# A change to a kernel

A Trainium2 kernel in Tile for eight cores. Each change is traced through the code before it is run; then its result is given, and at the end why.

## The inputs

From the reference program:

~~~python
kernel_name = 'mk_xattn_seq_d2_seqx_r2_835238'
~~~

The reference program's inputs, by name, type and shape, before any split over the cores:

~~~text
x: bfloat16 [2, 2048, 512]
ctx_1024: bfloat16 [2, 77, 512]
L0_xattn_sa_wq: bfloat16 [512, 512]
L0_xattn_sa_wk: bfloat16 [512, 512]
L0_xattn_sa_wv: bfloat16 [512, 512]
L0_xattn_sa_wo: bfloat16 [512, 512]
L0_xattn_ca_wq: bfloat16 [512, 512]
L0_xattn_ca_wk: bfloat16 [512, 512]
L0_xattn_ca_wv: bfloat16 [512, 512]
L0_xattn_ca_wo: bfloat16 [512, 512]
L0_xattn_g_sa: bfloat16 [512]
L0_xattn_b_sa: bfloat16 [512]
L0_xattn_g_qca: bfloat16 [512]
L0_xattn_b_qca: bfloat16 [512]
L0_xattn_g_kca: bfloat16 [512]
L0_xattn_b_kca: bfloat16 [512]
L0_xattn_g_vca: bfloat16 [512]
L0_xattn_b_vca: bfloat16 [512]
L0_xattn_g_out: bfloat16 [512]
L0_xattn_b_out: bfloat16 [512]
L0_xattn_ffn_w1: bfloat16 [2048, 512]
L0_xattn_ffn_b1: bfloat16 [2048]
L0_xattn_ffn_w2: bfloat16 [512, 2048]
L0_xattn_ffn_b2: bfloat16 [512]
L1_xattn_W_qkv: bfloat16 [1536, 512]
L1_xattn_b_qkv: bfloat16 [1536]
L1_xattn_W_o: bfloat16 [512, 512]
L1_xattn_b_o: bfloat16 [512]
L1_xattn_ln_gamma: bfloat16 [512]
L1_xattn_ln_beta: bfloat16 [512]
~~~

## The kernel

This version passes the check below. Parts that the changes do not touch are left out, as marked.

~~~python
import math
import concourse.bass as bass
import concourse.tile as tile
from concourse import mybir
from concourse.masks import make_identity
BF = mybir.dt.bfloat16
F32 = mybir.dt.float32
HF = mybir.dt.float16
I32 = mybir.dt.int32
ACTF = mybir.ActivationFunctionType
ALU = mybir.AluOpType
ENG = mybir.EngineType
ALL = ("core_a", "core_b", "hbm")
SCALE = 1.0 / math.sqrt(32.0)
SHIFT_SA = 60.0
SHIFT_CA = 45.0
SHIFT_L1 = 0.0
EPS = 1e-5
NK = 77
R_MIN = math.exp(-75.0)
R_MAX = math.exp(62.0)
def input_shard_spec():
    d = {"x": (None, ALL, None)}
    for n in ("sa_wo", "ca_wq", "ca_wk", "ca_wv", "ca_wo", "ffn_w1", "ffn_w2"):
        d["L0_xattn_" + n] = (ALL, None)
    d["L1_xattn_W_o"] = (ALL, None)
    return d
def kernel(tc, ins, outs):
# ... lines 29 to 33 left out
    with ExitStack() as es:
        cst = es.enter_context(tc.tile_pool(name="cst", bufs=1))
        pst_stack = ExitStack()
        pst = pst_stack.enter_context(tc.tile_pool(name="pst", bufs=8, space=bass.MemoryType.PSUM))
        _n = [0]
        def C(shape, dt, name):
            return cst.tile(shape, dt, name=name)
        def S(shape, dt, name):
            return stp.tile(shape, dt, name=name)
        def bank():
            _n[0] += 1
            return pst.tile([128, 512], F32, name=f"bk{_n[0]}", tag="bk")
        def slot():
            _n[0] += 1
            return ps.tile([128, 1024], F32, name=f"sc{_n[0]}", tag="sc")
        def tlslot():
            _n[0] += 1
            return ptl.tile([128, 512], F32, name=f"tl{_n[0]}", tag="tl")
        def accslot():
            _n[0] += 1
            return pacc.tile([128, 512], F32, name=f"acc{_n[0]}", tag="acc")
        w_names = ["so", "cq", "co", "lq", "lo"]
        W = {n: C([128, 4, 512], HF, "W" + n) for n in w_names}
        W1 = C([128, 4, 2048], HF, "W1")
        W2 = C([128, 16, 512], HF, "W2")
        KV = [C([128, 8, 520], HF, f"KV{h}") for h in range(4)]
        KD = [nc.dram_tensor(f"kvd{h}", [128, 8, 520], HF) for h in range(4)]
        KCD = [nc.dram_tensor(f"kcd{l}", [8, 64, 2 * NK], HF) for l in range(2)]
        vca = [C([NK, 8, 2, 2, 33], HF, f"vca{l}") for l in range(2)]
        KE = [nc.dram_tensor(f"kve{h}", [128, 8, 520], HF) for h in range(4)]
        YF = [nc.dram_tensor(f"yf{i}", [8, 128, 512], BF) for i in range(4)]
        FL = C([1, 8, 64], F32, "FL")
        YD = [nc.dram_tensor(f"yd{i}", [8, 128, 512], BF) for i in range(3)]
        YS = [C([128, 8, 256], BF, f"YS{i}") for i in range(2)]
# ... lines 68 to 71 left out
        NS = 26
        cc = es.enter_context(
            tc.collective(replica_groups=[list(range(8))], shared_outs=shared, sems=NS)
        )
        sem_i = [0]
        def allgather(pairs):
            s = cc.sems[sem_i[0]]
            sem_i[0] += 1
            tot = 0
            for dst, src, pat in pairs:
                tot += cc.remote_dma_broadcast_einops(dst, src, remote_sem=s, repeat=pat)
            cc.wait_inc(s, tot, acquire=[d for d, _, _ in pairs])
        stp2 = es.enter_context(tc.tile_pool(name="stp2", bufs=1))
        st_stack = ExitStack()
        stp = st_stack.enter_context(tc.tile_pool(name="stp", bufs=1))
        es.enter_context(tc.manual_schedule())
        def P2(shape, dt, name):
            return stp2.tile(shape, dt, name=name)
        q0 = C([128, 4, 512], HF, "q0")
        xt = S([128, 4, 512], BF, "xt")
        x = ins["x"]
        def load_x(b):
            nc.sync.dma_start(
                out=xt[:, 2 * b : 2 * b + 2, :], in_=x[b, :, :].rearrange("(t p) d -> p t d", p=128)
            )
        raw = {n: S([128, 4, 512], BF, "raw" + n) for n in ("sk", "sv", "sq")}
        def load_raw(n):
            nc.sync.dma_start(out=raw[n][:], in_=L0("sa_w" + n[1])[:, :].rearrange("(j p) d -> p j d", p=128))
# ... lines 100 to 109 left out
        ident = C([128, 128], BF, "ident")
        make_identity(nc, ident[:])
        identh = C([128, 128], HF, "identh")
# ... lines 113 to 115 left out
        KVs = [stp2.tile([128, 4, 520], HF, name=f"KVs{b}", tag=f"KVs{b}") for b in range(2)]
# ... lines 117 to 122 left out
        def bcast(pool, n, src, parts=128):
            t = pool.tile([parts, 512], BF, name="bc" + n)
            nc.sync.dma_start(out=t[:], in_=src.partition_broadcast(parts))
            return t
        def rstd(dst, var):
            nc.gpsimd.tensor_scalar(out=dst, in0=var, scalar1=EPS, scalar2=None, op0=ALU.add)
            nc.gpsimd.tensor_tensor(out=dst, in0=dst, in1=mhalf[0 : dst.shape[0], 0 : dst.shape[1]], op=ALU.pow)
        def psbf(t, n, dt=BF):
            return t[:].bitcast(dt)[:, 0:n]
        pwarm = bank()
        for i in range(10):
            nc.tensor.matmul(pwarm[:], lhsT=q0[:, 0, 0:128], rhs=zero, start=True, stop=True)
        gbsa = stp2.tile([128, 2, 512], BF, name="gbsa", tag="gz")
        for i, n in enumerate(("g_sa", "b_sa")):
            nc.sync.dma_start(out=gbsa[:, i, :], in_=L0(n)[:].partition_broadcast(128))
        ctx = P2([NK, 2, 512], BF, "ctx")
        nc.sync.dma_start(out=ctx[:], in_=ins["ctx_1024"].rearrange("b p d -> p b d"))
        off = 8
        PC = {}
# ... lines 142 to 150 left out
        nprow2 = off
        stk = {}
        PAIRS = [("ck", "cv"), ("so", "cq"), ("co", "lo"), ("lk", "lv"), ("lq", None)]
        LOFF = {"lq": 0, "lk": 512, "lv": 1024}
        pid = nc.sync.partition_id()
        for pr in PAIRS:
# ... lines 157 to 180 left out
        QT = C([128, 2, 4, 256], HF, "QT")
        Wt = {n: S([128, 4, 512], HF, "Wt" + n) for n in ("sk", "sv", "sq")}
        pcol1 = S([128, 8], F32, "pcol1")
        def trans_w(n):
            for g in range(2):
                p = bank()
                pv = psbf(p, 1024).rearrange("p (c o) -> p c o", c=2)
                for c in range(2):
                    for j in range(4):
                        nc.tensor.transpose(
                            pv[:, c, j * 128 : (j + 1) * 128],
                            raw[n][:, j, (2 * g + c) * 128 : (2 * g + c + 1) * 128], ident[:],
                        )
                evac("act" if g == 0 else "dve", Wt[n][:, 2 * g : 2 * g + 2, :], pv)
        def evac(eng, o, i):
            if eng == "act":
                nc.scalar.copy(out=o, in_=i)
            else:
                nc.vector.tensor_copy(out=o, in_=i)
        def ln_rows(b):
            st = stp.tile([128, 2, 6], F32, name=f"st{b}", tag="st", bufs=2)
            mv = stp.tile([128, 2, 2], F32, name=f"mv{b}", tag="mv", bufs=2)
            rs = stp.tile([128, 2], F32, name=f"rs{b}", tag="rs", bufs=2)
            z = stp.tile([128, 2, 512], HF, name=f"z{b}", tag="z0", bufs=2)
            for t in range(2):
                nc.vector.bn_stats(out=st[:, t, :], in_=xt[:, 2 * b + t, :])
                nc.vector.bn_aggr(out=mv[:, t, :], in_=st[:, t, :])
            rstd(rs[:], mv[:, :, 1])
            for t in range(2):
                nc.vector.tensor_scalar(
                    out=z[:, t, :], in0=xt[:, 2 * b + t, :], scalar1=mv[:, t, 0:1], scalar2=rs[:, t : t + 1],
                    op0=ALU.subtract, op1=ALU.mult,
                )
            return z
        def make_q0(b, z):
            for t in range(2):
                nc.vector.tensor_tensor(out=q0[:, 2 * b + t, :], in0=z[:, t, :], in1=gbsa[:, 0, :], op=ALU.mult)
                nc.vector.tensor_tensor(out=q0[:, 2 * b + t, :], in0=q0[:, 2 * b + t, :], in1=gbsa[:, 1, :], op=ALU.add)
        def trans_x(b, z):
            xn = stp.tile([128, 4, 256], HF, name=f"xn{b}", tag="xn", bufs=2)
# ... lines 221 to 241 left out
            return xn
        def proj_t(w, xn, dst):
            for g in range(2):
                pk = bank()
                for hh in range(2):
                    hg = 2 * g + hh
                    for c in range(4):
                        nc.tensor.matmul(
                            pk[:, hh * 256 : (hh + 1) * 256], lhsT=Wt[w][:, c, hg * 128 : (hg + 1) * 128],
                            rhs=xn[:, c, :], start=(c == 0), stop=(c == 3),
                        )
                evac("act" if g == 0 else "dve", dst[:, 2 * g : 2 * g + 2, 0:256],
                     pk[:].rearrange("p (h k) -> p h k", h=2))
        def proj_v(b, xn):
            for t in range(2):
                pvv = bank()
                for c in range(4):
                    nc.tensor.matmul(
                        pvv[:], lhsT=xn[:, c, t * 128 : (t + 1) * 128], rhs=Wt["sv"][:, c, :],
                        start=(c == 0), stop=(c == 3),
                    )
                o = KVs[b][:, :, 256 + t * 132 : 256 + (t + 1) * 132].rearrange("p h (e d) -> p h e d", d=33)[:, :, :, 0:32]
                evac("act" if t == 0 else "dve", o, pvv[:].rearrange("p (h e d) -> p h e d", h=4, e=4))
        p = bank()
        nc.tensor.transpose(psbf(p, 8), prow1[0:8, :], ident[0:8, 0:8])
        nc.scalar.copy(out=pcol1[:], in_=psbf(p, 8))
        z_0 = ln_rows(0)
        trans_w("sk")
        xn_0 = trans_x(0, z_0)
        trans_w("sv")
        proj_t("sk", xn_0, KVs[0])
        proj_v(0, xn_0)
        for hg in range(4):
            allgather([(KV[hg][:], KVs[0][:, hg, :], "R p f -> S p R f")])
        z_1 = ln_rows(1)
        trans_w("sq")
        proj_t("sq", xn_0, QT[:, 0, :, :])
        xn_1 = trans_x(1, z_1)
        proj_t("sk", xn_1, KVs[1])
        proj_v(1, xn_1)
        proj_t("sq", xn_1, QT[:, 1, :, :])
        make_q0(0, z_0)
        make_q0(1, z_1)
        st_stack.close()
        pst_stack.close()
        ps = es.enter_context(tc.tile_pool(name="ps", bufs=3, space=bass.MemoryType.PSUM, reuse_waits="tile"))
        pacc = es.enter_context(tc.tile_pool(name="pacc", bufs=1, space=bass.MemoryType.PSUM, reuse_waits="tile"))
        ptl = es.enter_context(tc.tile_pool(name="ptl", bufs=1, space=bass.MemoryType.PSUM, reuse_waits="tile"))
        wk = es.enter_context(tc.tile_pool(name="at", bufs=1, reuse_waits="tile"))
        pcol = C([128, 64], F32, "pcol")
        kcT = [C([128, 4, 2, NK], HF, f"kcT{l}") for l in range(2)]
        zc_ = stp2.tile([128, 2, 512], HF, name="zc", tag="gz")
        zc = zc_[0:NK, :, :]
        zkT = P2([128, 4, 2, NK], HF, "zkT")
        zvT = P2([128, 4, 2, NK], HF, "zvT")
        cT = P2([128, 4, 2, NK], HF, "cT")
        W12s = stp2.tile([128, 4, 520], HF, name="W12s", tag="KVs0")
        W12v = W12s[:].rearrange("p a b -> p (a b)")
        W1s = W12v[:, 0:1024].rearrange("p (c o) -> p c o", c=4)
        W2s = W12v[:, 1024:2048].rearrange("p (c o) -> p c o", c=16)
        def col(n, i):
            o = PC[n][0] + i
            return pcol[:, o : o + 1]
        zt = C([128, 256], HF, "zt")
        nc.vector.memset(zt[:], 0.0)
        class M:
            pe = act = dve = pool = 0.0
        SEM = 0.2
        def mm(o, lhsT, rhs, **kw):
            n = 1
            for d in rhs.shape[1:]:
                n *= d
            M.pe += max(n, 48) * lhsT.shape[0] / 128 / 1950
            nc.tensor.matmul(o, lhsT=lhsT, rhs=rhs, **kw)
        def tp(o, i, idt):
            M.pe += i.shape[1] / 1950
            nc.tensor.transpose(o, i, idt)
        def dve(dur, after=None):
            M.dve = max(M.dve, (M.pe if after is None else after) + SEM) + dur
            return M.dve
        bk = {"tl": [False, 0.0], 0: [False, 0.0], 1: [False, 0.0], 2: [False, 0.0]}
        slot_n = [0]
        endp = [False]
        def getp():
            kind = yield "ps"
            bk[kind][0] = True
            if kind == "tl":
                return tlslot(), kind
            slot_n[0] += 1
            return slot(), kind
        def rel(kind, at=None):
            bk[kind][0] = False
            bk[kind][1] = (M.dve if at is None else at) + SEM
        kvw = {}
        def prep_kv(l):
            w = kvw[l]
            src_k, src_v = (zkT, zvT) if l == 0 else (cT, cT)
            kl = P2([64, 2, NK], HF, f"kl{l}")
            vl = P2([NK, 2, 2, 33], HF, f"vl{l}")
            ks = P2([64, 2, 1], F32, f"ks{l}")
            nc.gpsimd.memset(vl[:, :, :, 32:33], 1.0)
            p, ph = yield from getp()
            pv = p[0:64, 0 : 2 * NK].rearrange("p (b k) -> p b k", b=2)
            for c in range(4):
                mm(pv, w[:, c, 0:64], src_k[:, c, :, :], start=(c == 0), stop=(c == 3))
            nc.vector.reduce_sum(ks[:, :, 0], pv, axis=mybir.AxisListType.X)
            nc.vector.tensor_scalar(out=ks[:], in0=ks[:], scalar1=-1.0 / NK, scalar2=None, op0=ALU.mult)
            nc.vector.tensor_tensor(out=kl[:], in0=pv, in1=ks[:].to_broadcast([64, 2, NK]), op=ALU.add)
            rel(ph, dve(1.2))
            allgather([(KCD[l][:, :, :], kl[:].rearrange("p b k -> p (b k)"), "R p f -> S R p f")])
            nc.sync.dma_start(
                out=kcT[l][:].rearrange("p h b k -> p h (b k)"),
                in_=KCD[l][:, :, :].rearrange("(h two) p f -> (two p) h f", two=2),
            )
            yield None
            p, ph = yield from getp()
            for b in range(2):
                for c in range(4):
                    mm(
                        p[0:NK, b * 64 : (b + 1) * 64], src_v[:, c, b, :], w[:, c, 64:128],
                        start=(c == 0), stop=(c == 3),
                    )
            pvv = p[0:NK, 0:128].rearrange("p (b h d) -> p b h d", b=2, d=32)
            if l == 0:
                nc.vector.tensor_copy(out=vl[:, :, :, 0:32], in_=pvv)
            else:
                for b in range(2):
                    nc.vector.tensor_tensor(
                        out=vl[:, b, :, 0:32], in0=pvv[:, b], in1=bbv[:].rearrange("p (h d) -> p h d", d=32), op=ALU.add
                    )
            rel(ph, dve(0.5))
            allgather([
                (vca[l][:].rearrange("p r b h d -> p r (b h d)"), vl[:].rearrange("p b h d -> p (b h d)"), "R p f -> S p R f")
            ])
            yield None
        def prep():
            p, ph = yield from getp()
            tp(psbf(p, nprow2), prow2[0:nprow2, :], ident[0:nprow2, 0:nprow2])
            nc.vector.tensor_copy(out=pcol[:, 0:nprow2], in_=psbf(p, nprow2))
            stc = P2([NK, 2, 6], F32, "stc")
            mvc = P2([NK, 2, 2], F32, "mvc")
            rsc = P2([NK, 2], F32, "rsc")
            for b in range(2):
                nc.vector.bn_stats(out=stc[:, b, :], in_=ctx[:, b, :])
                nc.vector.bn_aggr(out=mvc[:, b, :], in_=stc[:, b, :])
            rstd(rsc[:], mvc[:, :, 1])
            for b in range(2):
                nc.vector.tensor_scalar(
                    out=zc[:, b, :], in0=ctx[:, b, :], scalar1=mvc[:, b, 0:1], scalar2=rsc[:, b : b + 1],
                    op0=ALU.subtract, op1=ALU.mult,
                )
            rel(ph, dve(4.0))
            yield None
            def prep_pair(pr):
                t = stk[pr]
                p, ph = yield from getp()
                n = 128 if pr[1] else 64
                pv = psbf(p, 512).rearrange("p (c o) -> p c o", c=4)[:, :, 0:n]
                for c in range(4):
                    tp(pv[:, c, :], t[0:n, c * 128 : (c + 1) * 128], ident[0:n, 0:n])
                s = P2([128, 4, n], HF, "snd" + pr[0])
                nc.vector.tensor_copy(out=s[:], in_=pv)
                rel(ph, dve(0.6))
                if pr[0] in ("ck", "lk"):
                    kvw[0 if pr[0] == "ck" else 1] = s
                    return
                allgather([
                    (W[m][:].rearrange("p c (r o) -> p c r o", r=8), s[:, :, 64 * i : 64 * i + 64], "R p c o -> S p c R o")
                    for i, m in enumerate(pr) if m
                ])
            yield from prep_pair(PAIRS[0])
            for src, which in ((zc, 0), (ctx, 1)):
                p, ph = yield from getp()
                pv = psbf(p, 640, HF if which == 0 else BF).rearrange("p (c b k) -> p c b k", c=4, b=2)
                for b in range(2):
                    for c in range(4):
                        tp(
                            pv[:, c, b, 0:NK], src[:, b, c * 128 : (c + 1) * 128], (identh if which == 0 else ident)[0:NK, 0:NK]
                        )
                yield None
                if which == 0:
                    for c in range(4):
                        for dst, g, bb in ((zkT, "g_kca", "b_kca"), (zvT, "g_vca", "b_vca")):
                            nc.vector.tensor_scalar(
                                out=dst[:, c, :, :], in0=pv[:, c, :, 0:NK], scalar1=col(g, c), scalar2=col(bb, c),
                                op0=ALU.mult, op1=ALU.add,
                            )
                        dve(0.5)
                else:
                    for b in range(2):
                        nc.vector.tensor_copy(out=cT[:, :, b, :], in_=pv[:, :, b, 0:NK])
                    dve(0.8)
                rel(ph)
                yield None
            yield from prep_kv(0)
            yield from prep_pair(PAIRS[1])
            yield from prep_pair(PAIRS[2])
            p, ph = yield from getp()
            pv = psbf(p, 1024).rearrange("p (c o) -> p c o", c=4)
            for c in range(4):
                for t in range(2):
                    tp(pv[:, c, t * 128 : (t + 1) * 128], w1l[:, t, c * 128 : (c + 1) * 128], ident[:])
            nc.vector.tensor_copy(out=W1s, in_=pv)
            w1v = W1[:].rearrange("p c (r o) -> p c r o", r=8)
            allgather([(w1v[:, c : c + 2], W1s[:, c : c + 2, :], "R p c o -> S p c R o") for c in (0, 2)])
            rel(ph, dve(1.1))
            yield None
            p, ph = yield from getp()
            pv = psbf(p, 1024).rearrange("p (c o) -> p c o", c=16)
            for c in range(16):
                tp(pv[:, c, :], w2l[:, c * 128 : (c + 1) * 128], ident[0:64, 0:64])
            nc.vector.tensor_copy(out=W2s, in_=pv)
            w2v = W2[:].rearrange("p c (r o) -> p c r o", r=8)
            allgather([(w2v[:, i : i + 8], W2s[:, i : i + 8, :], "R p c o -> S p c R o") for i in (0, 8)])
            rel(ph, dve(1.1))
            yield None
            for pr in PAIRS[3:]:
                yield from prep_pair(pr)
            allgather([(KD[hg][:, :, :], KVs[1][:, hg, :], "R p f -> S p R f") for hg in range(4)])
            yield from prep_kv(1)
        r_all = C([128, 4, 48], F32, "r_all")
        On = [C([128, 512], HF, f"On{i}") for i in range(4)]
        def slots_free():
            x, y_ = bk[slot_n[0] % 3], bk[(slot_n[0] + 1) % 3]
            return 1e9 if x[0] or y_[0] else max(x[1], y_[1])
        def exp_time():
            k = slot_n[0] % 3
            slot_n[0] += 1
            M.act = max(M.act, M.pe + SEM) + 0.91
            bk[k][1] = M.act + SEM
            return M.act + SEM
        def emit_scores(qb, hg, j):
            b, t = divmod(qb, 2)
# ... lines 475 to 485 left out
        def emit_exp(sl):
            pts = []
            for s in sl:
                _n[0] += 1
                pt = wk.tile([128, 1024], BF, name=f"pt{_n[0]}", tag="pt", bufs=4)
                nc.scalar.activation(out=pt[:], in_=s[:], func=ACTF.Exp, bias=-SHIFT_SA, scale=SCALE)
                pts.append(pt)
            return pts
        def norm(dst, acc, nh, r):
            v = acc[:, 0 : nh * 33].rearrange("p (h d) -> p h d", d=33)
            nc.vector.reciprocal(out=r, in_=v[:, :, 32])
            nc.vector.tensor_tensor(
                out=dst.rearrange("p (h d) -> p h d", d=32), in0=v[:, :, 0:32],
                in1=r.unsqueeze(2).to_broadcast([128, nh, 32]), op=ALU.mult,
            )
        def tail_bufs(par):
            mk = lambda shape, dt, n: wk.tile(shape, dt, name=f"t{par}{n}")
            if par == 0:
                r = [mk([128, 512], F32, f"r{i}")[:] for i in range(2)]
                f = mk([128, 16, 128], HF, "f")[:]
            else:
                kv1 = stp2.tile([128, 1040], F32, name="t1r", tag="KVs1")
                r = [kv1[:, 0:512], kv1[:, 512:1024]]
                f = stp2.tile([128, 2080], HF, name="t1f", tag="KVs0")[:, 0:2048].rearrange("p (a b) -> p a b", a=16)
            return {
                "dT": [mk([128, 4, 128], HF, f"dT{i}")[:] for i in range(2)],
                "z": [mk([128, 512], HF, f"z{i}")[:] for i in range(2)],
                "r": r, "q1": [mk([128, 512], HF, "q1")[:]], "q2b": [mk([128, 512], F32, "q2b")[:]],
                "qT": [mk([128, 4, 128], HF, "qT")[:]], "f": [f],
                "x1": [mk([128, 512], HF, "x1")[:]], "oc": [mk([128, 512], HF, "oc")[:]],
                "ptc": [mk([NK, 1024], BF, f"ptc{i}")[:] for i in range(2)], "y": [mk([128, 512], BF, "y")[:]],
            }
        nfin = [0]
        ones = C([128, 64], F32, "ones")
        nc.vector.memset(ones[:], 1.0)
        flag = C([1, 1], I32, "flag")
        def flags():
            t1 = wk.tile([128, 192], F32, name="chk1")
            t2 = wk.tile([128, 1], F32, name="chk2")
            mine = C([1, 64], F32, "flmine")
            rv = r_all[:].rearrange("p a b -> p (a b)")
            nc.vector.tensor_scalar(out=t1[:], in0=rv, scalar1=R_MIN, scalar2=None, op0=ALU.is_ge)
            nc.vector.scalar_tensor_tensor(out=t1[:], in0=rv, scalar=R_MAX, in1=t1[:], op0=ALU.is_le, op1=ALU.mult)
            nc.vector.tensor_reduce(out=t2[:], in_=t1[:], axis=mybir.AxisListType.X, op=ALU.min)
            nc.vector.tensor_scalar(out=t2[:], in0=t2[:], scalar1=-1.0, scalar2=1.0, op0=ALU.mult, op1=ALU.add)
# ... lines 531 to 533 left out
            rel(ph, dve(1.5))
            allgather([(FL[:], mine[:], "R p f -> S p R f")])
        def flag_value():
            f1 = wk.tile([1, 1], F32, name="flmax")
            nc.vector.tensor_reduce(
                out=f1[:], in_=FL[:].rearrange("p r f -> p (r f)"), axis=mybir.AxisListType.X, op=ALU.max
            )
            nc.vector.tensor_copy(out=flag[:], in_=f1[:])
            return nc.values_load(flag[0:1, 0:1], min_val=0, max_val=128)
        def slow_path():
            for qb in (2, 3, 0, 1):
                b, t = divmod(qb, 2)
                if qb == 0:
                    for hg in range(4):
                        nc.sync.dma_start(out=KV[hg][:], in_=KE[hg][:, :, :])
                for hg in range(4):
                    acc = accslot()
                    for h in range(4):
                        hs = slice(32 * h, 32 * h + 32)
                        sl = [slot(), slot()]
                        for i in range(4):
                            nc.tensor.matmul(
                                sl[i // 2][:, (i % 2) * 512 : (i % 2 + 1) * 512],
                                lhsT=QT[hs, b, hg, t * 128 : (t + 1) * 128], rhs=KV[hg][hs, 2 * i : 2 * i + 2, 0:256],
                                start=True, stop=True,
                            )
                        m = wk.tile([128, 2], F32, name=f"sm{qb}{hg}{h}", tag="sm", bufs=2)
                        nm = wk.tile([128, 1], F32, name=f"snm{qb}{hg}{h}", tag="snm", bufs=2)
                        for i in range(2):
                            nc.vector.reduce_max(m[:, i : i + 1], sl[i][:], axis=mybir.AxisListType.X)
                        nc.vector.reduce_max(nm[:], m[:], axis=mybir.AxisListType.X)
                        nc.vector.tensor_scalar(out=nm[:], in0=nm[:], scalar1=-SCALE, scalar2=None, op0=ALU.mult)
                        for i in range(2):
                            pq = wk.tile([128, 1024], BF, name=f"pq{qb}{hg}{h}{i}", tag="pt", bufs=4)
                            nc.scalar.activation(out=pq[:], in_=sl[i][:], func=ACTF.Exp, bias=nm[:, 0:1], scale=SCALE)
                            pT = wk.tile([128, 1024], BF, name=f"pT{qb}{hg}{h}{i}", tag="pt", bufs=4)
                            pp = tlslot()
                            for k in range(8):
                                nc.tensor.transpose(
                                    psbf(pp, 1024)[:, k * 128 : (k + 1) * 128], pq[:, k * 128 : (k + 1) * 128], ident[:]
                                )
                            nc.vector.tensor_copy(out=pT[:], in_=psbf(pp, 1024))
                            for k in range(8):
                                R, half = 4 * i + k // 2, k % 2
                                nc.tensor.matmul(
                                    acc[:, h * 33 : (h + 1) * 33], lhsT=pT[:, k * 128 : (k + 1) * 128],
                                    rhs=KV[hg][:, R, 256 + half * 132 + h * 33 : 256 + half * 132 + (h + 1) * 33],
                                    start=(h == 0 and i == 0 and k == 0), stop=(i == 1 and k == 7), skip_group_check=True,
                                )
                    rr = wk.tile([128, 4], F32, name=f"srr{qb}{hg}", tag="srr", bufs=2)
                    norm(On[qb][:, hg * 128 : (hg + 1) * 128], acc, 4, rr[:])
                endp[0] = False
                g, w = tail(qb, False, True), None
                try:
                    while True:
                        w = g.send("tl" if w == "ps" else None)
                except StopIteration:
                    pass
        tb = {}
        par_ = [0]
        def tail(qb, last, slow=False):
            b = qb // 2
            par = 0 if slow else qb % 2
            if par not in tb:
                tb[par] = tail_bufs(par)
            B = tb[par]
            rot = {}
            class V:
                def __init__(self, ap):
                    self.ap = ap
                def __getitem__(self, k):
                    return self.ap[k] if k != slice(None) else self.ap
            def T(shape, dt, name, bufs=1):
                rot[name] = rot.get(name, -1) + 1
                return V(B[name][rot[name] % len(B[name])])
            def Ts(shape, dt, name, bufs=2):
                _n[0] += 1
                return wk.tile(shape, dt, name=f"{name}_{_n[0]}", tag=f"{name}{par}", bufs=bufs)
            def transposes(src, affine=None):
                d = T([128, 4, 128], HF, "dT", 2)
                multi = endp[0]
                for g in range(2 if multi else 1):
                    cs = range(2 * g, 2 * g + 2) if multi else range(4)
                    p, ph = yield from getp()
                    pv = psbf(p, 512, HF).rearrange("p (c q) -> p c q", c=4)
                    for c in cs:
                        tp(pv[:, c, :], src[:, c * 128 : (c + 1) * 128], identh[:])
                    act = multi and g == 1
                    for c in cs if affine else cs[0:1]:
                        if affine is None:
                            evac("act" if act else "dve", d[:, cs[0] : cs[-1] + 1, :], pv[:, cs[0] : cs[-1] + 1, :])
                        elif act:
                            nc.scalar.activation(
                                out=d[:, c, :], in_=pv[:, c, :], func=ACTF.Identity,
                                scale=col(affine[0], c), bias=col(affine[1], c),
                            )
                        else:
                            nc.vector.tensor_scalar(
                                out=d[:, c, :], in0=pv[:, c, :], scalar1=col(affine[0], c), scalar2=col(affine[1], c),
                                op0=ALU.mult, op1=ALU.add,
                            )
                    if act:
                        M.act = max(M.act, M.pe + SEM) + 0.5
                        rel(ph, M.act)
                    else:
                        rel(ph, dve((0.35 if affine is None else 1.05) / (2 if multi else 1)))
                yield (max(M.dve, M.act) if multi else M.dve) + SEM
                return d
            def stats(r):
                st = Ts([128, 6], F32, "tst", 2)
                mv = Ts([128, 2], F32, "tmv", 2)
                rs = Ts([128, 1], F32, "trs", 2)
                nc.vector.bn_stats(out=st[:], in_=r)
                nc.vector.bn_aggr(out=mv[:], in_=st[:])
                rstd(rs[:], mv[:, 1:2])
                M.pool = max(M.pool, dve(0.85) + SEM) + 0.95
                return mv, rs
            def normalize(r, mv, rs):
                z = T([128, 512], HF, "z", 2)
                nc.vector.tensor_scalar(
                    out=z[:], in0=r, scalar1=mv[:, 0:1], scalar2=rs[:, 0:1], op0=ALU.subtract, op1=ALU.mult
                )
                dve(0.46, M.pool)
                return z
            def proj_out(oT, w, resid):
                p, ph = yield from getp()
                for c in range(4):
                    mm(p[:, 0:512], oT[:, c, :], w[:, c, :], start=(c == 0), stop=(c == 3))
                    if c < 3:
                        yield None
                r = T([128, 512], F32, "r", 2)
                nc.vector.tensor_tensor(out=r[:], in0=p[:, 0:512], in1=resid, op=ALU.add)
                rel(ph, dve(0.6))
                return r
            def qproj(xT, w, bias):
# ... lines 669 to 698 left out
                return d
            def cattn(l, qT, roff, shift):
                yield "slots"
                sl = [slot(), slot()]
# ... lines 703 to 738 left out
            def cattn_max(l, qT, roff, shift):
# ... lines 740 to 742 left out
                for g in range(2):
# ... lines 744 to 754 left out
                    pb = wk.tile([128, 1024], BF, name=f"pb{l}{g}{qb}", tag="pt", bufs=4)
# ... lines 756 to 776 left out
                    r_ = Ts([128, 8], F32, "cr")
                    nc.vector.reciprocal(out=r_[:], in_=v[:, :, 32])
                    nc.vector.tensor_tensor(
                        out=ov[:, :, 2 * g : 2 * g + 2, :].rearrange("p h r d -> p r h d"),
                        in0=p[:, 0:264].rearrange("p (r h d) -> p r h d", r=2, d=33)[:, :, :, 0:32],
                        in1=r_[:].rearrange("p (r h) -> p r h", r=2).unsqueeze(3).to_broadcast([128, 2, 4, 32]), op=ALU.mult,
                    )
                return o
                yield
            if slow:
                cattn = cattn_max
            oT = yield from transposes(On[qb])
            r1 = yield from proj_out(oT, W["so"], q0[:, qb, :])
            mv, rs = stats(r1[:])
            z1 = normalize(r1[:], mv, rs)
            q1 = T([128, 512], HF, "q1")
            nc.gpsimd.tensor_tensor(out=q1[:], in0=z1[:], in1=bg_q[:], op=ALU.mult)
            nc.gpsimd.tensor_tensor(out=q1[:], in0=q1[:], in1=bb_q[:], op=ALU.add)
            M.pool += 2.5
            yield M.dve + SEM
            zT = yield from transposes(z1, ("g_qca", "b_qca"))
            qT = yield from qproj(zT, W["cq"], None)
            o = yield from cattn(0, qT, 16, SHIFT_CA)
            oT = yield from transposes(o)
            r2 = yield from proj_out(oT, W["co"], q1[:])
# ... lines 802 to 830 left out
            yield M.dve + SEM
            p, ph = yield from getp()
            for m in range(16):
                mm(p[:, 0:512], f[:, m, :], W2[:, m, :], start=(m == 0), stop=(m == 15))
                if m < 15:
                    yield None
            x1 = T([128, 512], HF, "x1")
            nc.vector.tensor_tensor(out=x1[:], in0=p[:, 0:512], in1=q2b[:], op=ALU.add)
            rel(ph, dve(0.6))
            x1b = T([128, 512], F32, "q2b")
            nc.gpsimd.tensor_tensor(out=x1b[:], in0=x1[:], in1=bbo[:], op=ALU.add)
            yield M.dve + SEM
            xT = yield from transposes(x1)
            qT = yield from qproj(xT, W["lq"], "bq")
            o = yield from cattn(1, qT, 32, SHIFT_L1)
            nfin[0] += 1
            if nfin[0] == 4:
                yield from flags()
            oT = yield from transposes(o)
# ... lines 850 to 852 left out
            nc.vector.scalar_tensor_tensor(
                out=yg[:], in0=r4[:], scalar=mv[:, 0:1], in1=blg[:], op0=ALU.subtract, op1=ALU.mult
            )
            y = T([128, 512], BF, "y")
            nc.vector.scalar_tensor_tensor(
                out=y[:], in0=yg[:], scalar=rs[:, 0:1], in1=blb[:], op0=ALU.mult, op1=ALU.add
            )
            t = qb % 2
            ov = out[b, :, :].rearrange("(r t p) d -> t p r d", r=8, t=2)[t]
            if slow:
                allgather([(YF[qb][:, :, :], y[:], "R p f -> S R p f")])
                nc.sync.dma_start(out=ov.rearrange("p r d -> r p d"), in_=YF[qb][:, :, :])
            elif qb < 3:
                allgather([(YD[qb][:, :, :], y[:], "R p f -> S R p f")])
                nc.sync.dma_start(out=ov.rearrange("p r d -> r p d"), in_=YD[qb][:, :, :])
            else:
                for i in range(2):
                    h_ = slice(256 * i, 256 * i + 256)
                    allgather([(YS[i][:], y[:, h_], "R p f -> S p R f")])
                for i in range(2):
                    h_ = slice(256 * i, 256 * i + 256)
                    (nc.sync if i == 0 else nc.scalar).dma_start(out=ov[:, :, h_], in_=YS[i][:])
        quads = [(qb, hg, j) for qb in range(4) for hg in range(4) for j in range(4)]
        tails = [(prep(), None)]
        gens = []
        NACT = 2
        accs = {}
        pend = []
        fillable = [False]
        nexp = [0]
        def fill(until):
            while fillable[0] and M.pe + 0.14 < until:
                mm(accs[0][:, 256:512], zt[:, 0:128], zt[:], start=False, stop=True, skip_group_check=True)
            M.pe = max(M.pe, until)
        def ready(g, i):
            w = g[1]
            if w is None:
                return 0.0
            if w == "slots":
                return slots_free()
            if w == "ps":
                return min(bank_free())[0]
            if isinstance(w, tuple):
                return 0.0 if i >= w[1] else 1e9
            return w
        def bank_free():
            ks = ["tl"] + ([slot_n[0] % 3] if endp[0] else [])
            return [(1e9 if bk[k][0] else bk[k][1], n, k) for n, k in enumerate(ks)]
        def tails_ready(i):
            while tails and len(gens) < NACT and all(tails[0][1] != g[2] for g in gens):
                t_ = tails.pop(0)
                gens.append([t_[0], None, t_[1]])
            return [(ready(g, i), g) for g in gens]
        def tail_step(g):
            try:
                g[1] = g[0].send(min(bank_free())[2] if g[1] == "ps" else None)
            except StopIteration:
                gens.remove(g)
        def pv_piece():
            (qb, hg, j), pts, hh, hl, _, qi = pend.pop(0)
            h = 2 * hh + hl
            if j == 0 and h == 0:
                accs[0] = accslot()
            acc = accs[0]
            for k in range(4):
                R, half = 2 * j + k // 2, k % 2
                mm(
                    acc[:, h * 33 : (h + 1) * 33],
                    pts[hh][:, hl * 512 + k * 128 : hl * 512 + (k + 1) * 128],
                    KV[hg][:, R, 256 + half * 132 + h * 33 : 256 + half * 132 + (h + 1) * 33],
                    start=(j == 0 and k == 0 and h == 0), stop=(j == 3 and k == 3), skip_group_check=True,
                )
            fillable[0] = not (j == 3 and h == 3)
            if j == 3 and h == 3:
                norm(On[qb][:, hg * 128 : (hg + 1) * 128], acc, 4, r_all[:, qb, hg * 4 : hg * 4 + 4])
                dve(0.45)
                if hg == 3:
                    tails.append((tail(qb, qb == 3), qb % 2))
                if qb == 0:
                    nc.sync.dma_start(out=KE[hg][:, :, :], in_=KV[hg][:])
                if qb == 1:
                    nc.sync.dma_start(out=KV[hg][:], in_=KD[hg][:, :, :])
        i = 0
        while i < len(quads) or pend:
            endp[0] = i == len(quads)
            tr = tails_ready(i)
            sf = slots_free()
            ok = i < len(quads) and not (pend and pend[0][5] <= i - 2)
            now = [g for r_, g in tr if r_ <= M.pe]
            sl_g = [g for g in now if g[1] == "slots"]
            if sl_g:
                tail_step(sl_g[0])
            elif ok and sf <= M.pe:
                qd = quads[i]
                sl = emit_scores(*qd)
                M.pe += 0.2
                pts = emit_exp(sl)
                for hh in range(2):
# ... lines 951 to 954 left out
            elif pend and pend[0][4] <= M.pe:
                pv_piece()
            elif now:
                tail_step(now[0])
            else:
                c = [r_ for r_, g in tr]
                if ok:
                    c.append(sf)
                if pend:
                    c.append(pend[0][4])
                fill(min(c))
        fillable[0] = False
        endp[0] = True
        while True:
            tr = tails_ready(1000)
            if not tr:
                break
            r_, g = min(tr, key=lambda v: max(v[0], M.pe))
            M.pe = max(M.pe, r_)
            tail_step(g)
        v = flag_value()
        with tc.If(v > 0):
            slow_path()
~~~

## The check

Each version is built for the chip and then run in the instruction-level simulator with its race detector on. The run must end, and the outputs must be finite and agree with the reference within bounds. A version can fail by a data race, a semaphore race, a deadlock, NaN or inf, wrong values, a read of memory that it has not written, or a refusal by the build. The simulator fills memory that was never written with NaN and refuses most reads of bytes that still belong to an earlier tile. Tile gives a tile its slot at its first write; tiles of one tag take their slots in the order in which the code first writes them, while other ready work may be reordered; a deadlock over slots is found when the kernel is built.

## Change 1, to the kernel above

~~~diff
--- before.py
+++ after.py
@@ -82,8 +82,7 @@
                 tot += cc.remote_dma_broadcast_einops(dst, src, remote_sem=s, repeat=pat)
             cc.wait_inc(s, tot, acquire=[d for d, _, _ in pairs])
         stp2 = es.enter_context(tc.tile_pool(name="stp2", bufs=1))
-        st_stack = ExitStack()
-        stp = st_stack.enter_context(tc.tile_pool(name="stp", bufs=1))
+        stp = es.enter_context(tc.tile_pool(name="stp", bufs=1))
         es.enter_context(tc.manual_schedule())
         def P2(shape, dt, name):
             return stp2.tile(shape, dt, name=name)
@@ -273,24 +272,17 @@
         proj_v(0, xn_0)
         for hg in range(4):
             allgather([(KV[hg][:], KVs[0][:, hg, :], "R p f -> S p R f")])
-        z_1 = ln_rows(1)
         trans_w("sq")
         proj_t("sq", xn_0, QT[:, 0, :, :])
-        xn_1 = trans_x(1, z_1)
-        proj_t("sk", xn_1, KVs[1])
-        proj_v(1, xn_1)
-        proj_t("sq", xn_1, QT[:, 1, :, :])
-        make_q0(0, z_0)
-        make_q0(1, z_1)
-        st_stack.close()
+        z_1 = ln_rows(1)
         pst_stack.close()
         ps = es.enter_context(tc.tile_pool(name="ps", bufs=3, space=bass.MemoryType.PSUM, reuse_waits="tile"))
         pacc = es.enter_context(tc.tile_pool(name="pacc", bufs=1, space=bass.MemoryType.PSUM, reuse_waits="tile"))
         ptl = es.enter_context(tc.tile_pool(name="ptl", bufs=1, space=bass.MemoryType.PSUM, reuse_waits="tile"))
-        wk = es.enter_context(tc.tile_pool(name="at", bufs=1, reuse_waits="tile"))
+        wk = es.enter_context(tc.tile_pool(name="at", bufs=1))
         pcol = C([128, 64], F32, "pcol")
         kcT = [C([128, 4, 2, NK], HF, f"kcT{l}") for l in range(2)]
-        zc_ = stp2.tile([128, 2, 512], HF, name="zc", tag="gz")
+        zc_ = stp2.tile([128, 2, 512], HF, name="zc", tag="zc")
         zc = zc_[0:NK, :, :]
         zkT = P2([128, 4, 2, NK], HF, "zkT")
         zvT = P2([128, 4, 2, NK], HF, "zvT")
@@ -322,6 +314,7 @@
         bk = {"tl": [False, 0.0], 0: [False, 0.0], 1: [False, 0.0], 2: [False, 0.0]}
         slot_n = [0]
         endp = [False]
+        istate = [0]
         def getp():
             kind = yield "ps"
             bk[kind][0] = True
@@ -375,9 +368,6 @@
             ])
             yield None
         def prep():
-            p, ph = yield from getp()
-            tp(psbf(p, nprow2), prow2[0:nprow2, :], ident[0:nprow2, 0:nprow2])
-            nc.vector.tensor_copy(out=pcol[:, 0:nprow2], in_=psbf(p, nprow2))
             stc = P2([NK, 2, 6], F32, "stc")
             mvc = P2([NK, 2, 2], F32, "mvc")
             rsc = P2([NK, 2], F32, "rsc")
@@ -385,12 +375,11 @@
                 nc.vector.bn_stats(out=stc[:, b, :], in_=ctx[:, b, :])
                 nc.vector.bn_aggr(out=mvc[:, b, :], in_=stc[:, b, :])
             rstd(rsc[:], mvc[:, :, 1])
-            for b in range(2):
-                nc.vector.tensor_scalar(
-                    out=zc[:, b, :], in0=ctx[:, b, :], scalar1=mvc[:, b, 0:1], scalar2=rsc[:, b : b + 1],
-                    op0=ALU.subtract, op1=ALU.mult,
-                )
-            rel(ph, dve(4.0))
+            dve(1.6)
+            p, ph = yield from getp()
+            tp(psbf(p, nprow2), prow2[0:nprow2, :], ident[0:nprow2, 0:nprow2])
+            nc.vector.tensor_copy(out=pcol[:, 0:nprow2], in_=psbf(p, nprow2))
+            rel(ph, dve(0.2))
             yield None
             def prep_pair(pr):
                 t = stk[pr]
@@ -409,7 +398,14 @@
                     (W[m][:].rearrange("p c (r o) -> p c r o", r=8), s[:, :, 64 * i : 64 * i + 64], "R p c o -> S p c R o")
                     for i, m in enumerate(pr) if m
                 ])
-            yield from prep_pair(PAIRS[0])
+            yield from prep_pair(PAIRS[1])
+            yield from prep_pair(PAIRS[2])
+            for b in range(2):
+                nc.vector.tensor_scalar(
+                    out=zc[:, b, :], in0=ctx[:, b, :], scalar1=mvc[:, b, 0:1], scalar2=rsc[:, b : b + 1],
+                    op0=ALU.subtract, op1=ALU.mult,
+                )
+            dve(0.8)
             for src, which in ((zc, 0), (ctx, 1)):
                 p, ph = yield from getp()
                 pv = psbf(p, 640, HF if which == 0 else BF).rearrange("p (c b k) -> p c b k", c=4, b=2)
@@ -433,9 +429,8 @@
                     dve(0.8)
                 rel(ph)
                 yield None
+            yield from prep_pair(PAIRS[0])
             yield from prep_kv(0)
-            yield from prep_pair(PAIRS[1])
-            yield from prep_pair(PAIRS[2])
             p, ph = yield from getp()
             pv = psbf(p, 1024).rearrange("p (c o) -> p c o", c=4)
             for c in range(4):
@@ -455,10 +450,64 @@
             allgather([(w2v[:, i : i + 8], W2s[:, i : i + 8, :], "R p c o -> S p c R o") for i in (0, 8)])
             rel(ph, dve(1.1))
             yield None
-            for pr in PAIRS[3:]:
-                yield from prep_pair(pr)
+            print('DBG own1 start', istate[0], round(M.pe,1))
+            yield from own_1()
+            print('DBG own1 end', istate[0], round(M.pe,1))
+            yield from prep_pair(PAIRS[4])
+            yield from prep_pair(PAIRS[3])
+            yield from prep_kv(1)
             allgather([(KD[hg][:, :, :], KVs[1][:, hg, :], "R p f -> S p R f") for hg in range(4)])
-            yield from prep_kv(1)
+            make_q0(0, z_0)
+            make_q0(1, z_1)
+            print('DBG prep end', istate[0], round(M.pe,1))
+            dve(3.2)
+        def own_1():
+            xn = stp.tile([128, 4, 256], HF, name="xn1", tag="xn", bufs=2)
+            for g in range(2):
+                p, ph = yield from getp()
+                pv = psbf(p, 512, HF).rearrange("p (c r) -> p c r", c=2)
+                for t in range(2):
+                    for cc_ in range(2):
+                        c = 2 * g + cc_
+                        tp(pv[:, cc_, t * 128 : (t + 1) * 128], z_1[:, t, c * 128 : (c + 1) * 128], identh[:])
+                for cc_ in range(2):
+                    c = 2 * g + cc_
+                    nc.vector.tensor_scalar(
+                        out=xn[:, c, :], in0=pv[:, cc_, :], scalar1=pcol1[:, c : c + 1],
+                        scalar2=pcol1[:, 4 + c : 5 + c], op0=ALU.mult, op1=ALU.add,
+                    )
+                rel(ph, dve(0.75))
+                yield None
+            yield M.dve + SEM
+            def kq(w, dst):
+                for g in range(2):
+                    p, ph = yield from getp()
+                    for hh in range(2):
+                        for c in range(4):
+                            mm(
+                                p[:, hh * 256 : (hh + 1) * 256], Wt[w][:, c, (2 * g + hh) * 128 : (2 * g + hh + 1) * 128],
+                                xn[:, c, :], start=(c == 0), stop=(c == 3),
+                            )
+                            if c == 1:
+                                yield None
+                        yield None
+                    evac("dve", dst[:, 2 * g : 2 * g + 2, 0:256], p[:, 0:512].rearrange("p (h k) -> p h k", h=2))
+                    rel(ph, dve(0.6))
+                    yield None
+            yield from kq("sk", KVs[1])
+            for t in range(2):
+                p, ph = yield from getp()
+                for c in range(4):
+                    mm(
+                        p[:, 0:512], xn[:, c, t * 128 : (t + 1) * 128], Wt["sv"][:, c, :],
+                        start=(c == 0), stop=(c == 3),
+                    )
+                    yield None
+                o = KVs[1][:, :, 256 + t * 132 : 256 + (t + 1) * 132].rearrange("p h (e d) -> p h e d", d=33)[:, :, :, 0:32]
+                evac("dve", o, p[:, 0:512].rearrange("p (h e d) -> p h e d", h=4, e=4))
+                rel(ph, dve(0.6))
+                yield None
+            yield from kq("sq", QT[:, 1, :, :])
         r_all = C([128, 4, 48], F32, "r_all")
         On = [C([128, 512], HF, f"On{i}") for i in range(4)]
         def slots_free():
@@ -499,21 +548,43 @@
                 in1=r.unsqueeze(2).to_broadcast([128, nh, 32]), op=ALU.mult,
             )
         def tail_bufs(par):
-            mk = lambda shape, dt, n: wk.tile(shape, dt, name=f"t{par}{n}")
+            def on(pool, tag, n, dt, bufs=1):
+                _n[0] += 1
+                return pool.tile([128, n], dt, name=f"tb{par}{tag}{_n[0]}", tag=tag, bufs=bufs)
+            def split(t, n):
+                w = t.shape[1] // n
+                return [t[:, i * w : (i + 1) * w] for i in range(n)]
             if par == 0:
-                r = [mk([128, 512], F32, f"r{i}")[:] for i in range(2)]
-                f = mk([128, 16, 128], HF, "f")[:]
+                f = on(stp, "rawsq", 2048, HF)[:]
+                r = split(on(stp, "rawsk", 1024, F32), 2)
+                ptc = split(on(stp, "rawsv", 2048, BF), 2)
+                dz = split(on(stp, "Wtsk", 2048, HF), 4)
+                ox = split(on(stp, "Wtsv", 2048, HF), 4)
+                q2b = on(stp, "xn", 512, F32, 2)[:]
+                y = wk.tile([128, 512], BF, name="ty0")[:]
+            elif par == 1:
+                f = on(stp2, "KVs0", 2080, HF)[:, 0:2048]
+                r = split(on(stp2, "KVs1", 1040, F32), 1)[0]
+                r = [r[:, 0:512], r[:, 512:1024]]
+                ptc = split(on(stp, "Wtsq", 2048, BF), 2)
+                dz = split(on(stp, "xt", 2048, HF), 4)
+                ox = split(on(stp, "z0", 1024, HF, 2), 2) + split(on(stp, "z0", 1024, HF, 2), 2)
+                q2b = on(stp, "xn", 512, F32, 2)[:]
+                y = wk.tile([128, 512], BF, name="ty1")[:]
             else:
-                kv1 = stp2.tile([128, 1040], F32, name="t1r", tag="KVs1")
-                r = [kv1[:, 0:512], kv1[:, 512:1024]]
-                f = stp2.tile([128, 2080], HF, name="t1f", tag="KVs0")[:, 0:2048].rearrange("p (a b) -> p a b", a=16)
+                v0, v1, v2 = [KV[i][:].rearrange("p r f -> p (r f)") for i in range(3)]
+                f = v0[:, 0:2048]
+                r = [v0[:, 2048 + 1024 * i : 3072 + 1024 * i].bitcast(F32) for i in range(2)]
+                ptc = [v1[:, 1024 * i : 1024 * i + 1024].bitcast(BF) for i in range(2)]
+                q2b = v1[:, 2048:3072].bitcast(F32)
+                dz = [v2[:, 512 * i : 512 * i + 512] for i in range(4)]
+                ox = [v2[:, 2048 + 512 * i : 2560 + 512 * i] for i in range(4)]
+                y = v1[:, 3072:3584].bitcast(BF)
+            q3 = lambda a_: a_.rearrange("p (h q) -> p h q", h=4)
             return {
-                "dT": [mk([128, 4, 128], HF, f"dT{i}")[:] for i in range(2)],
-                "z": [mk([128, 512], HF, f"z{i}")[:] for i in range(2)],
-                "r": r, "q1": [mk([128, 512], HF, "q1")[:]], "q2b": [mk([128, 512], F32, "q2b")[:]],
-                "qT": [mk([128, 4, 128], HF, "qT")[:]], "f": [f],
-                "x1": [mk([128, 512], HF, "x1")[:]], "oc": [mk([128, 512], HF, "oc")[:]],
-                "ptc": [mk([NK, 1024], BF, f"ptc{i}")[:] for i in range(2)], "y": [mk([128, 512], BF, "y")[:]],
+                "dT": [q3(dz[0]), q3(dz[1])], "z": dz[2:4], "r": r, "q1": [ox[0]], "q2b": [q2b], "qT": [q3(ox[1])],
+                "f": [f.rearrange("p (a b) -> p a b", a=16)], "x1": [ox[2]], "oc": [ox[3]],
+                "ptc": [t[0:NK, :] for t in ptc], "y": [y],
             }
         nfin = [0]
         ones = C([128, 64], F32, "ones")
@@ -543,9 +614,9 @@
         def slow_path():
             for qb in (2, 3, 0, 1):
                 b, t = divmod(qb, 2)
-                if qb == 0:
+                if t == 0:
                     for hg in range(4):
-                        nc.sync.dma_start(out=KV[hg][:], in_=KE[hg][:, :, :])
+                        nc.sync.dma_start(out=KV[hg][:], in_=(KD if b else KE)[hg][:, :, :])
                 for hg in range(4):
                     acc = accslot()
                     for h in range(4):
@@ -593,7 +664,7 @@
         par_ = [0]
         def tail(qb, last, slow=False):
             b = qb // 2
-            par = 0 if slow else qb % 2
+            par = 0 if slow else (0, 1, 0, 2)[qb]
             if par not in tb:
                 tb[par] = tail_bufs(par)
             B = tb[par]
@@ -786,6 +857,7 @@
             if slow:
                 cattn = cattn_max
             oT = yield from transposes(On[qb])
+            print('DBG tail', qb, 'start', istate[0], round(M.pe,1))
             r1 = yield from proj_out(oT, W["so"], q0[:, qb, :])
             mv, rs = stats(r1[:])
             z1 = normalize(r1[:], mv, rs)
@@ -857,6 +929,7 @@
             nc.vector.scalar_tensor_tensor(
                 out=y[:], in0=yg[:], scalar=rs[:, 0:1], in1=blb[:], op0=ALU.mult, op1=ALU.add
             )
+            print('DBG tail', qb, 'end', istate[0], round(M.pe,1))
             t = qb % 2
             ov = out[b, :, :].rearrange("(r t p) d -> t p r d", r=8, t=2)[t]
             if slow:
@@ -875,7 +948,7 @@
         quads = [(qb, hg, j) for qb in range(4) for hg in range(4) for j in range(4)]
         tails = [(prep(), None)]
         gens = []
-        NACT = 2
+        NACT = [2]
         accs = {}
         pend = []
         fillable = [False]
@@ -899,7 +972,9 @@
             ks = ["tl"] + ([slot_n[0] % 3] if endp[0] else [])
             return [(1e9 if bk[k][0] else bk[k][1], n, k) for n, k in enumerate(ks)]
         def tails_ready(i):
-            while tails and len(gens) < NACT and all(tails[0][1] != g[2] for g in gens):
+            if i == len(quads):
+                NACT[0] = 3
+            while tails and len(gens) < NACT[0] and all(g[2] is not None and tails[0][1] != g[2] for g in gens):
                 t_ = tails.pop(0)
                 gens.append([t_[0], None, t_[1]])
             return [(ready(g, i), g) for g in gens]
@@ -926,8 +1001,9 @@
             if j == 3 and h == 3:
                 norm(On[qb][:, hg * 128 : (hg + 1) * 128], acc, 4, r_all[:, qb, hg * 4 : hg * 4 + 4])
                 dve(0.45)
+                print('DBG norm', qb, hg, i, round(M.pe,1))
                 if hg == 3:
-                    tails.append((tail(qb, qb == 3), qb % 2))
+                    tails.append((tail(qb, qb == 3), (0, 1, 0, 2)[qb]))
                 if qb == 0:
                     nc.sync.dma_start(out=KE[hg][:, :, :], in_=KV[hg][:])
                 if qb == 1:
@@ -935,6 +1011,7 @@
         i = 0
         while i < len(quads) or pend:
             endp[0] = i == len(quads)
+            istate[0] = i
             tr = tails_ready(i)
             sf = slots_free()
             ok = i < len(quads) and not (pend and pend[0][5] <= i - 2)
@@ -965,13 +1042,16 @@
                 fill(min(c))
         fillable[0] = False
         endp[0] = True
+        NACT[0] = 3
         while True:
             tr = tails_ready(1000)
             if not tr:
                 break
-            r_, g = min(tr, key=lambda v: max(v[0], M.pe))
-            M.pe = max(M.pe, r_)
-            tail_step(g)
+            now = [g for r_, g in tr if r_ <= M.pe]
+            if now:
+                tail_step(now[-1])
+            else:
+                M.pe = min(r_ for r_, g in tr)
         v = flag_value()
         with tc.If(v > 0):
             slow_path()
~~~

### Trace

1. Hunks in order.
 - `stp` stays open to the end.
 - Batch 1's `trans_x`, `proj_t`, `proj_v` and both `make_q0` calls leave the prologue, and `ln_rows(1)` moves later.
 - `at` loses `reuse_waits`, and `zc` gets its own tag.
 - `prep` is reordered: pairs 1 and 2 first, then the `zc` work, then pair 0 and `prep_kv(0)`.
 - After W1 and W2 come `own_1`, pair 4, pair 3, `prep_kv(1)`, then the allgather into `KD`, then `make_q0`.
 - `own_1` is new and uses the `tl` PSUM slot, `KVs[1]` and `QT[:, 1]`.
 - `tail_bufs` aliases old `stp` and `stp2` tags, and for `par == 2` it aliases `KV[0..2]`.
 - `slow_path` reloads KV at each `t == 0`.
 - `tails_ready` holds tails while a generator with `g[2]` None is active, and NACT becomes 3 at the end.
 - The final drain loop changes, and prints are added.

2. `par == 2` aliases. One KV row holds 8*520 = 4160 halves. In `v0`, 2048 + 2*1024 = 4096; in `v1` the last index is 3584; in `v2` it is 4096. All fit. Tail 3 is appended at `hg == 3` of qb 3, after the last matmul that reads KV. These are views of live tiles, so Tile orders the writes after the reads. Closed.

3. Slow path with destroyed KV: `if t == 0` and `(KD if b else KE)[hg]` reload all four tiles for qb 2 and again for qb 0. Those tails use `par = 0`, which does not touch KV. Closed.

4. Rotating tags. `xn` has two slots: `xn_0`, `xn1`, then the par 0 tile, then the par 1 tile. `z0` has two: `z_0`, `z_1`, then the two par 1 tiles. The last readers of `xn1`, `z_0` and `z_1` are `own_1` and `make_q0`, all emitted inside prep; `xn_0` is last read in the prologue. The guard `all(g[2] is not None ...)` admits a tail only after prep has ended, so the replacements are written later in code than those readers. `KVs1` passes to `r` after the KD allgather. No cycle is visible.

5. Operands of `own_1`. `psbf(p, 512, HF)` takes transposes of fp16 `z_1` with `identh`, so the dtypes agree. `pcol1` is filled in the prologue. `Wt["sk"]`, `Wt["sv"]` and `Wt["sq"]` are filled by `trans_w`, and `stp` is still open. A `[128, 512]` fp32 output fills one 2 KiB bank, which is the matmul limit the Trainium skill's PSUM page gives. Legal.

6. Is `QT[:, 1]` written before its scores? Those scores begin at quad 32. Two activations per quad are modelled at 0.91 each, so quads advance about 1.82 apart and quad 32 is near 58. This deadline is compared below.

7. `KD` has an earlier deadline. On the last piece of a head group, `if qb == 1:` issues `nc.sync.dma_start(out=KV[hg][:], in_=KD[hg][:, :, :])`. For hg 0 that is quad 4*4 + 3 = 19. Quad 19 is emitted near 34 and its exps end near 36.5. `ok` refuses new quads when `pend[0][5] <= i - 2`, so quad 19's last piece must be emitted before quad 21. The copy is emitted near 37 to 39.

8. When is the KD allgather emitted? While prep runs, `endp[0]` is false, so `bank_free` offers only `tl`. Each piece must wait for the previous piece's `rel`. The lower bound, with PE time plus 0.2, DVE time and 0.2 per piece:
 - `pcol` 2.2; pair 1 at 3.5; pair 2 at 4.7.
 - `zc`: eight transposes cost 0.53 and four times 0.5 follows the added 0.8, giving about 7.7.
 - `ctx` 9.4; pair 0 at 10.6.
 - `prep_kv(0)`: keys 0.32 + 0.2 + 1.2 + 0.2 reach 12.6, values reach 13.7.
 - W1 15.8; W2 with sixteen transposes 18.3.
 - `own_1` transposes: 2 * 1.41, giving 21.1.
 - `kq("sk")`: per g, eight matmuls of 256 columns cost 1.05 plus 1.0, giving 25.2.
 - V: two pieces of 2.05, giving 29.3.
 - `kq("sq")`: 33.4.
 - Pairs 4 and 3: 35.9.
 - `prep_kv(1)`: keys reach 37.9, and the value matmuls put PE at about 38.1.
 The KD allgather follows the last `yield None`, so 38.1 is the bound with no interference at all.

9. Interference. The branches `elif ok and sf <= M.pe` and `elif pend and pend[0][4] <= M.pe` come before `elif now`. Each quad takes 0.2 and sixteen `mm` calls at 32/1950, about 0.46, for scores and sixteen matmuls at 48/1950, about 0.4, hence about 0.86 of every 1.82. Prep's own PE work is about 12, much of it in `own_1`, which yields often and lets quads in. That adds roughly 3, waits at the pieces add about 2, and each `norm` adds 0.45 to `M.dve`. Prep therefore reaches the KD allgather near 43 to 45, with `i` about 24.

10. Can the quads slip as much? A quad is ready 0.2 after the first exp of its predecessor ends, which leaves about 0.5 of slack before ScalarE idles. Only the W2 chunk of 1.05, and occasionally a chunk of 0.53, exceeds that. Slippage of one or two units moves quad 19 to about 39 or 40, still below step 9. `emit_scores` is partly left out; the `M.pe += 0.2` and `exp_time` that are shown support the rate.

11. Consequence. The copy `KV[0] <- KD[0]` is emitted while no write to `KD[0]` has been emitted. `KD` is a DRAM tensor whose only writer is `allgather([(KD[hg][:, :, :], KVs[1][:, hg, :], ...)])`. Tile orders this core's accesses by the code's order, so this is a read before the first write, and this core's own later write is made to wait for the read rather than the reverse. In the old order the prep pieces without `own_1` sum to about 22 before this allgather, which met the deadline. The copy for hg 1, quad 23 near 44, may be early too.

12. Remaining places. `QT[:, 1]` finishes near 40, well before 58. `make_q0` precedes every tail through the guard. The final loop advances `M.pe` to the smallest ready time; a generator waiting on a held bank shows 1e9, but its holder is itself runnable. Closed.

13. Forecast: the first fault met is the copy of `KD[0]` into `KV[0]` before `KD[0]` has any data. It rests on the modelled emission times, with a margin of about five units, so some doubt stays. The bytes were never written, so they hold the NaN fill. The reading ranks as a read of unwritten memory, with NaN as the nearest alternative label.

Verdict before the run: it reads memory that it has not written, or goes out of bounds (chance of passing: 27 in 100).

### Result

The version produced NaN or inf.

~~~text
concourse.bass_interp.WorkerFailure: Worker process crashed during simulation: 1 (exit code 1), 6 (exit code 1)
Worker 1 raised bass_rust.NonfiniteError: kvd0 has 532480 nan elements, 100%
(The other workers' errors are in this exception's `raised`, and on stderr.)
~~~

## Why change 1 failed

Another version passed the same check. Against the failing version (the hunks that bear on the fault; 3 others are left out):

~~~diff
--- before.py
+++ after.py
@@ -275,6 +275,9 @@
         trans_w("sq")
         proj_t("sq", xn_0, QT[:, 0, :, :])
         z_1 = ln_rows(1)
+        xn_1 = trans_x(1, z_1)
+        proj_t("sk", xn_1, KVs[1])
+        proj_v(1, xn_1)
         pst_stack.close()
         ps = es.enter_context(tc.tile_pool(name="ps", bufs=3, space=bass.MemoryType.PSUM, reuse_waits="tile"))
         pacc = es.enter_context(tc.tile_pool(name="pacc", bufs=1, space=bass.MemoryType.PSUM, reuse_waits="tile"))
@@ -450,64 +453,34 @@
             allgather([(w2v[:, i : i + 8], W2s[:, i : i + 8, :], "R p c o -> S p c R o") for i in (0, 8)])
             rel(ph, dve(1.1))
             yield None
-            print('DBG own1 start', istate[0], round(M.pe,1))
-            yield from own_1()
-            print('DBG own1 end', istate[0], round(M.pe,1))
-            yield from prep_pair(PAIRS[4])
-            yield from prep_pair(PAIRS[3])
-            yield from prep_kv(1)
             allgather([(KD[hg][:, :, :], KVs[1][:, hg, :], "R p f -> S p R f") for hg in range(4)])
             make_q0(0, z_0)
             make_q0(1, z_1)
             print('DBG prep end', istate[0], round(M.pe,1))
             dve(3.2)
-        def own_1():
-            xn = stp.tile([128, 4, 256], HF, name="xn1", tag="xn", bufs=2)
+            tails.insert(0, (prep_b(), "b"))
+        pb_done = [False]
+        def prep_b():
+            yield from own_q()
+            yield from prep_pair(PAIRS[4])
+            yield from prep_pair(PAIRS[3])
+            yield from prep_kv(1)
+            pb_done[0] = True
+        def own_q():
             for g in range(2):
                 p, ph = yield from getp()
-                pv = psbf(p, 512, HF).rearrange("p (c r) -> p c r", c=2)
-                for t in range(2):
-                    for cc_ in range(2):
-                        c = 2 * g + cc_
-                        tp(pv[:, cc_, t * 128 : (t + 1) * 128], z_1[:, t, c * 128 : (c + 1) * 128], identh[:])
-                for cc_ in range(2):
-                    c = 2 * g + cc_
-                    nc.vector.tensor_scalar(
-                        out=xn[:, c, :], in0=pv[:, cc_, :], scalar1=pcol1[:, c : c + 1],
-                        scalar2=pcol1[:, 4 + c : 5 + c], op0=ALU.mult, op1=ALU.add,
-                    )
-                rel(ph, dve(0.75))
-                yield None
-            yield M.dve + SEM
-            def kq(w, dst):
-                for g in range(2):
-                    p, ph = yield from getp()
-                    for hh in range(2):
-                        for c in range(4):
-                            mm(
-                                p[:, hh * 256 : (hh + 1) * 256], Wt[w][:, c, (2 * g + hh) * 128 : (2 * g + hh + 1) * 128],
-                                xn[:, c, :], start=(c == 0), stop=(c == 3),
-                            )
-                            if c == 1:
-                                yield None
-                        yield None
-                    evac("dve", dst[:, 2 * g : 2 * g + 2, 0:256], p[:, 0:512].rearrange("p (h k) -> p h k", h=2))
-                    rel(ph, dve(0.6))
+                for hh in range(2):
+                    for c in range(4):
+                        mm(
+                            p[:, hh * 256 : (hh + 1) * 256], Wt["sq"][:, c, (2 * g + hh) * 128 : (2 * g + hh + 1) * 128],
+                            xn_1[:, c, :], start=(c == 0), stop=(c == 3),
+                        )
+                        if c == 1:
+                            yield None
                     yield None
-            yield from kq("sk", KVs[1])
-            for t in range(2):
-                p, ph = yield from getp()
-                for c in range(4):
-                    mm(
-                        p[:, 0:512], xn[:, c, t * 128 : (t + 1) * 128], Wt["sv"][:, c, :],
-                        start=(c == 0), stop=(c == 3),
-                    )
-                    yield None
-                o = KVs[1][:, :, 256 + t * 132 : 256 + (t + 1) * 132].rearrange("p h (e d) -> p h e d", d=33)[:, :, :, 0:32]
-                evac("dve", o, p[:, 0:512].rearrange("p (h e d) -> p h e d", h=4, e=4))
+                evac("dve", QT[:, 1, 2 * g : 2 * g + 2, :], p[:, 0:512].rearrange("p (h k) -> p h k", h=2))
                 rel(ph, dve(0.6))
                 yield None
-            yield from kq("sq", QT[:, 1, :, :])
         r_all = C([128, 4, 48], F32, "r_all")
         On = [C([128, 512], HF, f"On{i}") for i in range(4)]
         def slots_free():
~~~

`own_1` sits in `prep` before `allgather([(KD[hg][:, :, :], KVs[1][:, hg, :], ...)])`, the only writer of `KD` and now after `prep_kv(1)`. The main loop is independent of prep: when a head group of `qb == 1` ends, it issues `nc.sync.dma_start(out=KV[hg][:], in_=KD[hg][:, :, :])`. For hg 0 that follows quad 19, near 37 to 39 in modelled time, while prep cannot reach the allgather before about 38 even undisturbed, and step 9 puts it at 43 to 45 once the main loop's work comes between. So the copy is emitted first. The `cc.wait_inc(s, tot, acquire=...)` inside `allgather` holds this core's accesses to `KD` that come after it in the code, not those before it, so it cannot hold the earlier copy.

The message fits: 128 * 8 * 520 = 532480, all of `kvd0`, so no core's block had landed. The message does not name the reader, but in the printed code the only other reader of `KD` is `slow_path`, which is emitted after the allgather, so the reader is this copy.

The deciding rule is the code's: a read waits only for writes that come before it in program order. The repair computes batch 1's K and V in the prologue (`proj_t("sk", xn_1, KVs[1])`, `proj_v(1, xn_1)`) and sends `KD` right after W2, leaving only the query part and layer 1 for `prep_b`. That cures it.

On a chip there would be harm too: the printed code would load whatever those DRAM bytes held as batch 1's keys and values (not run).

The trace in hindsight. The forecast was right about the cause; the result is reported as NaN, which step 13 put second with "NaN as the nearest alternative label". Steps 7, 8 and 11 decided it: quad 19, the 38.1 bound, and the copy before the only writer. The sums of step 8 recount. Step 11's "about 22" for the old order recounts as well: the allgather follows the last pair's transposes without a yield, at about 22.1, which meets the deadline. Steps 9 and 10 estimated the interference, and step 10 leaned on the partly left-out `emit_scores`; the message settles that doubt for hg 0. Step 10's slack of 0.5 leaves out the `SEM` in `M.act = max(M.act, M.pe + SEM) + 0.91` and the 0.26 that the sixteen `mm` calls of `emit_scores` add; with both the slack is about 0.05, so every chunk of 0.53 can overrun it, which did not change the outcome. Hg 1 stays open, as the run stopped first. No second fault was named.

To carry over. When work is added to a generator that is interleaved with a main loop by modelled time, compare the earliest time at which its writes are emitted with the time at which the loop emits their reads, here the `KD` allgather against the copy after quad 19.
